# A change to a kernel

A Trainium2 kernel in raw Bass. Each change is traced through the code before it is run; then its result is given, and at the end why.

## The inputs

The reference program's inputs, by name, type and shape:

~~~text
x: float32 [2, 2048, 512]
cond_1024: float32 [2, 512]
L0_cond_Wm: float32 [512, 3072]
L0_cond_bm: float32 [3072]
L0_cond_Lam_re: float32 [128]
L0_cond_Lam_im: float32 [128]
L0_cond_B_re: float32 [128, 512]
L0_cond_B_im: float32 [128, 512]
L0_cond_C_re: float32 [512, 128]
L0_cond_C_im: float32 [512, 128]
L0_cond_D_diag: float32 [512]
L0_cond_log_step: float32 [128]
L0_cond_Wc: float32 [512, 1024]
L0_cond_bc: float32 [1024]
L0_cond_W1: float32 [512, 2048]
L0_cond_b1: float32 [2048]
L0_cond_W2: float32 [2048, 512]
L0_cond_b2: float32 [512]
L1_cond_ln_g: float32 [512]
L1_cond_ln_b: float32 [512]
L1_cond_Wg: float32 [512, 512]
L1_cond_bg: float32 [512]
L1_cond_Wb: float32 [512, 512]
L1_cond_bb: float32 [512]
L1_cond_Wqkv: float32 [1536, 512]
L1_cond_bqkv: float32 [1536]
L1_cond_Wp: float32 [512, 512]
L1_cond_bp: float32 [512]
L1_cond_W1: float32 [2048, 512]
L1_cond_b1: float32 [2048]
L1_cond_W2: float32 [512, 2048]
L1_cond_b2: float32 [512]
~~~

## The kernel

This version passes the check below. Parts that the changes do not touch are left out, as marked.

~~~python
import concourse.bass as bass
from concourse import mybir
from contextlib import ExitStack
B, L, D = 2, 2048, 512
OPERAND_STEP = 128
P = 128
KT = D // P
FF = 2048
FT = FF // P
HEADS, HD = 16, 32
HG = P // HD
NG = HEADS // HG
CH = 512
NCH = L // CH
TT = CH // P
# ... lines 16 to 22 left out
V_GAIN_A, V_SHIFT_A, V_GAIN_F, V_SHIFT_F, V_GAIN_1, V_SHIFT_1, V_GATE_A, V_GATE_F = range(8)
NV, NVC = 8, 7
# ... lines 25 to 46 left out
def ln_inverse(dve, root, mean2, var, inv, off, chain, at):
# ... lines 48 to 50 left out
    dve.wait_ge(chain, at + 2)
    dve.tensor_tensor(off[:, :], off[:, :], var[:, :], ALU.mult).then_inc(chain, 1)
    dve.wait_ge(chain, at + 3)
    dve.tensor_scalar(off[:, :], off[:, :], -0.5, 1.5, ALU.mult, ALU.add).then_inc(chain, 1)
    dve.wait_ge(chain, at + 4)
    dve.tensor_tensor(inv[:, :], inv[:, :], off[:, :], ALU.mult).then_inc(chain, 1)
    dve.wait_ge(chain, at + 5)
    dve.scalar_tensor_tensor(out=off[:, :], in0=mean2[:, :], scalar=-0.5, in1=inv[:, :], op0=ALU.mult, op1=ALU.mult).then_inc(chain, 1)
def wqkv_rows(a):
    return a["L1_cond_Wqkv"].rearrange("(m p j) k -> j p m k", p=P, j=3)
def prep_stage(nc, sb, sem, psum, a, ident, columns, s5, x, wgb, lent, vec_dram):
    wm = lent[:5] + [s5["y_first"]]
# ... lines 63 to 71 stand in the diff
    b_bar = sb("b_bar", [P, 2, D])
    tmp = sb("prep_tmp", [P, D])
    scr = sb("prep_scr", [P, 64])
    pow2 = sb("prep_pow2", [P, 1], I32)
    u, u_hi, u_lo, norm, prod, gate = (s5[n] for n in ("u", "u_hi0", "u_lo0", "norm", "prod", "gate"))
    c_in = [u[n][:, :].rearrange("d (k q) -> d k q", q=P) for n in range(2)]
    stats, moment = s5["stats"], s5["moment"]
    var, root, rough, square, inv, off = (s5[n] for n in ("var", "root", "rough", "square", "inv", "off"))
    ld_lam, ld_b, ld_cd, ld_cond, ld_row, ld_wc, ld_wgb = (sem(f"prep_ld_{n}") for n in ("lam", "b", "cd", "cond", "row", "wc", "wgb"))
    ld_wm = [sem(f"prep_ld_wm{n}") for n in range(2)]
    ident_ready = sem("ident_ready")
    cond_tp, cond_ready = sem("cond_tp"), sem("cond_ready")
    sec_ready, rows_copied = sem("sec_ready"), sem("rows_copied")
    gb_tp, gb_ready = sem("gb_tp"), sem("gb_ready")
# ... lines 86 to 100 stand in the diff
    def rows(v, n):
        return v.rearrange("(o n d) -> o n d", o=1, n=n)
    with nc.Block() as block:
        @block.sync
        def _(sp):
            def load_wm(n):
                sp.dma_start(wm[n][:, :, :], a["L0_cond_Wm"].rearrange("(k p) n -> p k n", p=P)[:, :, n * D:(n + 1) * D]).then_inc(ld_wm[n // 4], 16)
            sp.dma_start(cond[:, :], a["cond_1024"]).then_inc(ld_cond, 16)
            for n, name in enumerate(("Lam_re", "Lam_im", "log_step")):
# ... lines 110 to 112 left out
            for n, name in enumerate(("B_re", "B_im")):
                sp.dma_start(b_in[:, n, :], a["L0_cond_" + name]).then_inc(ld_b, 16)
            for n in range(2, 4):
                load_wm(n)
# ... lines 117 to 124 stand in the diff
            sp.dma_start(d_rows[:, :], a["L0_cond_D_diag"].rearrange("(k p) -> k p", p=P)).then_inc(ld_cd, 16)
            sp.dma_start(x[1][:, :, :], a["x"][1, 0:CH].rearrange("(t p) d -> p t d", p=P)).then_inc(ld_x[1], 16)
            for n, name in enumerate(("Wg", "Wb")):
                sp.dma_start(wgb[n][:, :, :], a["L1_cond_" + name].rearrange("(m p) k -> p m k", p=P)).then_inc(ld_wgb, 16)
            for n in range(4, 6):
# ... lines 130 to 153 stand in the diff
        @block.tensor
        def _(pe):
            def project(group):
                for k in range(KT):
# ... lines 158 to 173 stand in the diff
                mm = pe.transpose(psum[:, SMALL, k * B:(k + 1) * B], cond[:, k * P:(k + 1) * P], ident[0:B, 0:B])
            mm.then_inc(cond_tp, 1)
            pe.wait_ge(cond_ready, 1)
# ... lines 177 to 179 left out
            for part in range(2):
                for k in range(KT):
                    mm = pe.transpose(psum[:, BOTH + part, k * P:(k + 1) * P], b_bar[:, part, k * P:(k + 1) * P], ident[:, :])
                mm.then_inc(b_tp, 1)
            pe.wait_ge(ld_cd, 48)
            pe.transpose(psum[:, SECOND, 0:KT], d_rows[:, :], ident[0:KT, 0:KT]).then_inc(d_tp, 1)
            for n in range(2):
                for k in range(KT):
# ... lines 188 to 222 stand in the diff
                act.wait_ge(sec_ready, group + 1)
                act.activation(out, projection(group, n), ACT.Identity, bias=plus).then_inc(rows_copied, 1)
# ... lines 225 to 276 stand in the diff
            def link(instruction):
                done[0] += 1
                instruction.then_inc(chain, 1)
                dve.wait_ge(chain, done[0])
            used = [0]
            def col():
                used[0] += 1
                return scr[:, used[0] - 1:used[0]]
# ... lines 285 to 300 left out
            def sine_cosine(sine, cosine, x):
# ... lines 302 to 312 left out
                link(dve.tensor_scalar(j, j, MAGIC, None, ALU.subtract))
# ... lines 314 to 321 left out
                link(dve.scalar_tensor_tensor(out=sine, in0=s, scalar=q, in1=sine, op0=ALU.mult, op1=ALU.add))
                link(dve.tensor_tensor(cosine, s, t, ALU.mult))
                link(dve.scalar_tensor_tensor(out=cosine, in0=c, scalar=q, in1=cosine, op0=ALU.mult, op1=ALU.subtract))
# ... lines 325 to 337 stand in the diff
            link(dve.tensor_tensor(mag, lr, lr, ALU.mult))
            link(dve.scalar_tensor_tensor(out=mag, in0=li, scalar=li, in1=mag, op0=ALU.mult, op1=ALU.add))
            link(dve.reciprocal(mag, mag))
            link(dve.tensor_tensor(u, l_im, li, ALU.mult))
            link(dve.scalar_tensor_tensor(out=u, in0=l_re, scalar=lr, in1=u, op0=ALU.mult, op1=ALU.add))
            link(dve.tensor_tensor(c_re, u, mag, ALU.mult))
            link(dve.tensor_tensor(w, l_re, li, ALU.mult))
            link(dve.scalar_tensor_tensor(out=w, in0=l_im, scalar=lr, in1=w, op0=ALU.mult, op1=ALU.subtract))
            link(dve.tensor_tensor(c_im, w, mag, ALU.mult))
            dve.wait_ge(ld_b, 32)
            link(dve.tensor_scalar(tmp[:, :], b_in[:, 1, :], c_im, None, ALU.mult))
            link(dve.scalar_tensor_tensor(out=b_bar[:, 0, :], in0=b_in[:, 0, :], scalar=c_re, in1=tmp[:, :], op0=ALU.mult, op1=ALU.subtract))
# ... lines 350 to 360 left out
            def invert(c):
# ... lines 362 to 364 left out
                dve.scalar_tensor_tensor(out=square[:, :], in0=rough[:, :], scalar=-0.5, in1=rough[:, :], op0=ALU.mult, op1=ALU.mult).then_inc(inverse, 1)
                dve.wait_ge(inverse, INVERSE * c + 2)
                dve.tensor_tensor(square[:, :], square[:, :], var[:, :], ALU.mult).then_inc(inverse, 1)
                dve.wait_ge(inverse, INVERSE * c + 3)
                wait_count(dve, norm_ready, TT * c)
                dve.scalar_tensor_tensor(out=inv[:, :], in0=square[:, :], scalar=1.5, in1=rough[:, :], op0=ALU.add, op1=ALU.mult).then_inc(inverse, 1)
                dve.wait_ge(inverse, INVERSE * c + 4)
                dve.scalar_tensor_tensor(out=off[:, :], in0=moment[:, :, 0], scalar=-1.0, in1=inv[:, :], op0=ALU.mult, op1=ALU.mult).then_inc(inverse, 1)
            moments(0)
            invert(0)
            for n in range(2):
# ... lines 376 to 411 stand in the diff
    y, norm = ahead["y"], ahead["norm"]
    gate, turned = ahead["gate"], ahead["aux"]
    c_hi, c_lo = ([sb(f"s5_c_{part}{b}", [P, 2, D], F32R) for b in range(B)] for part in ("hi", "lo"))
    d_hi, d_lo = ([sb(f"s5_d_{part}{b}", [P, KT, P], F32R) for b in range(B)] for part in ("hi", "lo"))
    d_gated, stats, moment = s5["d_gated"], s5["stats"], s5["moment"]
    var, root, rough, square, inv, off = (s5[n] for n in ("var", "root", "rough", "square", "inv", "off"))
    u, prod = s5["u"], s5["prod"]
    u_hi, u_lo = ([s5[f"u_{part}0"], sb(f"u_{part}1", [P, KT, CH], F32R), ahead[f"u_{part}"]] for part in ("hi", "lo"))
    state = [sb(f"state{b}", [P, 2, CH]) for b in range(B)]
    s_hi, s_lo = ([sb(f"s_{part}{b}", [P, 2, CH], F32R) for b in range(B)] for part in ("hi", "lo"))
    x_ld, (y_ld, y_st) = s5["x_ld"], ([sem(f"s5_{n}{b}") for b in range(B)] for n in ("y_ld", "y_st"))
    whi_ready, wlo_dve, small_ld, w_ld = (ahead[n] for n in ("whi_ready", "wlo_dve", "small_ld", "w_ld"))
    w1_ld, y_first_ld, start = sem("s5_w1_ld"), sem("s5_y_first_ld"), sem("s5_start")
    chi_ready, clo_ready, dg_ready, dhi_ready, dlo_ready = (sem(f"s5_{n}") for n in ("chi", "clo", "dg", "dhi", "dlo"))
    stat, aggregated, var_ready, root_ready, inverse = (s5[n] for n in ("stat", "aggregated", "var_ready", "root_ready", "inverse"))
    norm_ready, tr_ready, u_ready, ulo_ready, cg_ready = (s5[n] for n in ("norm_ready", "tr_ready", "u_ready", "ulo_ready", "cg_ready"))
# ... lines 428 to 433 stand in the diff
        return x[c % B] if c < STEPS else y_first
    def rows(dram, c):
        at = c % B * L + c // B * CH
        return dram.rearrange("b l d -> (b l) d")[at:at + CH].rearrange("(t p) d -> p t d", p=P)
    def sync(sp):
        def load_x(c):
            sp.wait_ge(norm_ready, TT * (c - 1))
            sp.dma_start(x[c % B][:, :, :], rows(a["x"], c)).then_inc(x_ld[c % B], 16)
# ... lines 442 to 450 left out
        for piece, tile in enumerate(w1_stage[:2]):
            sp.dma_start(tile[:, :, :], a["L0_cond_W1"].rearrange("(k p) f -> p k f", p=P)[:, :, piece * D:(piece + 1) * D]).then_inc(w1_ld, 16)
        for c in range(STEPS):
# ... lines 454 to 457 left out
            if c == B + 1:
                sp.dma_start(y_first[:, :, :], rows(y_dram, 0)).then_inc(y_first_ld, 16)
            if c == STEPS - 1:
                sp.wait_ge(wlo_dve, 1)
# ... lines 462 to 467 stand in the diff
            pe.wait_ge(norm_ready, TT * (c + 1))
# ... lines 469 to 477 stand in the diff
            for k in range(KT):
                pe.wait_ge(ulo_ready, KT * c + k + 1)
                for n in range(2):
                    mm = split_matmuls(nc, psum[:, BU + 2 * (c % B) + n, :], s5["b_hi"][:, k, n * P:(n + 1) * P],
                                       s5["b_lo"][:, k, n * P:(n + 1) * P], u_hi[c % NU][:, k, :], u_lo[c % NU][:, k, :], k == 0, k == KT - 1)
            mm.then_inc(bu_ready, 1)
        def project_out(c, ts):
            b = c % B
            for t in ts:
# ... lines 487 to 497 left out
                for k in range(KT):
                    mm = split_matmuls(nc, out[:, k * P:(k + 1) * P], u_hi[c % NU][:, k, tok], u_lo[c % NU][:, k, tok],
                                       d_hi[b][:, k, :], d_lo[b][:, k, :], False, k == KT - 1)
# ... lines 501 to 506 stand in the diff
            turn(c + 1, (2, 3))
            if c > 0:
                project_out(c - 1, range(1, TT))
        project_out(STEPS - 1, range(TT))
    def scalar(act):
        def take_root(c):
            act.wait_ge(var_ready, c + 1)
            act.activation(root[:, :], var[:, :], ACT.Sqrt).then_inc(root_ready, 1)
        def normalise(c):
            act.wait_ge(inverse, INVERSE * (c + 1))
# ... lines 517 to 520 left out
        def modulate(c):
            gain, shift = (columns[:, v, :, c % B] for v in ((V_GAIN_A, V_SHIFT_A) if c < STEPS else (V_GAIN_F, V_SHIFT_F)))
# ... lines 523 to 530 left out
        def split_state(c):
            for n in range(2):
# ... lines 533 to 535 left out
                act.activation(s_hi[c % B][:, n, :], state[c % B][:, n, :], ACT.Copy).then_inc(shi_ready, 1)
        for b in range(B):
            for n in range(2):
                act.wait_ge(cg_ready, 2 * b + n + 1)
                act.activation(c_hi[b][:, n, :], prod[:, 2 * b + n, :], ACT.Copy).then_inc(chi_ready, 1)
        normalise(1)
# ... lines 542 to 548 stand in the diff
            if c == STEPS - 2:
                act.wait_ge(norm_ready, TT * STEPS)
                act.wait_ge(w1_ld, 32)
                act.activation(ahead["w1_hi"][:, :, :], w1_stage[0][:, :, :], ACT.Copy).then_inc(whi_ready, 1)
    def vector(dve):
# ... lines 554 to 568 left out
        def invert(c):
# ... lines 570 to 573 left out
            dve.wait_ge(inverse, INVERSE * c + 2)
            dve.tensor_tensor(square[:, :], square[:, :], var[:, :], ALU.mult).then_inc(inverse, 1)
            dve.wait_ge(inverse, INVERSE * c + 3)
            if c > 0:
                dve.wait_ge(norm_ready, TT * c)
            dve.scalar_tensor_tensor(out=inv[:, :], in0=square[:, :], scalar=1.5, in1=rough[:, :], op0=ALU.add, op1=ALU.mult).then_inc(inverse, 1)
            dve.wait_ge(inverse, INVERSE * c + 4)
            dve.scalar_tensor_tensor(out=off[:, :], in0=moment[:, :, 0], scalar=-1.0, in1=inv[:, :], op0=ALU.mult, op1=ALU.mult).then_inc(inverse, 1)
        def add_rows(c, t):
            b = c % B
            if t == 0:
# ... lines 585 to 590 stand in the diff
            dve.wait_ge(dg_ready, B)
            for b in range(B):
                for k in range(KT):
                    dve.tensor_scalar(d_hi[b][:, k, :], ident[:, :], d_gated[:, b, k:k + 1], None, ALU.mult).then_inc(dhi_ready, 1)
            for b in range(B):
                for k in range(KT):
                    dve.wait_ge(dhi_ready, KT * b + k + 1)
                    dve.scalar_tensor_tensor(out=d_lo[b][:, k, :], in0=ident[:, :], scalar=d_gated[:, b, k:k + 1],
                                             in1=d_hi[b][:, k, :].bitcast(F32), op0=ALU.mult, op1=ALU.subtract).then_inc(dlo_ready, 1)
# ... lines 600 to 604 left out
        for c in range(STEPS):
# ... lines 606 to 616 left out
            for n, (v, table) in enumerate(((re, cos), (im, sin), (im, cos), (re, sin))):
                dve.tensor_tensor(prod[:, n, :], v, table[:, :], ALU.mult).then_inc(prod_ready, 1)
            dve.wait_ge(prod_ready, 4 * (c + 1))
            for n, out in enumerate((re, im)):
                dve.wait_ge(turned_ready, 2 * c + n + 1)
                dve.tensor_tensor_scan(out, decay[:, :], turned[:, n, :], state[b][:, n, CH - 1:CH], ALU.mult, ALU.add).then_inc(scan_ready, 1)
# ... lines 623 to 625 left out
            for n, (v, table) in enumerate(((re, cos), (im, sin), (im, cos), (re, sin))):
                dve.tensor_tensor(prod[:, n, :], v, table[:, :], ALU.mult).then_inc(back_ready, 1)
# ... lines 628 to 633 stand in the diff
        def turn(c):
            for n, op in enumerate((ALU.add, ALU.subtract)):
# ... lines 636 to 639 left out
        def turn_back(c):
            for n, op in enumerate((ALU.subtract, ALU.add)):
# ... lines 642 to 650 left out
        def split_state(c):
            for n in range(2):
                pool.wait_ge(shi_ready, 2 * c + n + 1)
                pool.tensor_tensor(s_lo[c % B][:, n, :], state[c % B][:, n, :], s_hi[c % B][:, n, :].bitcast(F32), ALU.subtract).then_inc(slo_ready, 1)
# ... lines 655 to 660 left out
    def finished(engine):
        engine.wait_ge(cy_ready, TT * STEPS)
# ... lines 663 to 668 stand in the diff
        engine.wait_ge(ulo_ready, KT * (STEPS + 1))
    return {"sync": sync, "tensor": tensor, "scalar": scalar, "vector": vector, "gpsimd": gpsimd,
            "finished": finished, "stored": stored, "first_input": first_input}
def ffn_stage(nc, sb, sem, psum, a, ident, columns, state_space, ahead, w1_middle, later, stage, y_first, vec_dram, y_dram, z_dram):
# ... lines 673 to 682 left out
    norm = ahead["norm"]
# ... lines 684 to 689 left out
    root, inv, off, mean2, var, diff = (sb(f"ffn_ln_{n}", [P, TT]) for n in ("root", "inv", "off", "mean2", "var", "diff"))
    u_hi, u_lo, b1_rows = ahead["u_hi"], ahead["u_lo"], ahead["b1_rows"]
# ... lines 692 to 698 left out
    gate_ld, b1_tp, consts = (sem(f"ffn_{n}") for n in ("gate_ld", "b1_tp", "consts"))
    whi_pool, wlo_pool = sem("ffn_whi_pool"), sem("ffn_wlo_pool")
    stat, root_ready, ln_chain, norm_ready = (sem(f"ffn_{n}") for n in ("stat", "root", "ln_chain", "norm"))
    tr_ready, uhi_ready, u_ready, ulo_ready = (sem(f"ffn_{n}") for n in ("tr", "uhi", "u", "ulo"))
# ... lines 703 to 705 left out
    ACC, H, TR = 0, 4, 6
# ... lines 707 to 726 left out
        tile, before = held(w, p)
# ... lines 728 to 849 left out
        def back(i, b, following, last=False):
# ... lines 851 to 864 left out
    def scalar(act):
# ... lines 866 to 880 left out
        def split(i, b):
            c = 2 * i + b
            for k in range(KT):
                act.wait_ge(tr_ready, KT * c + k + 1)
                act.wait_ge(ulo_ready, KT * c + k + 1)
                gain, shift = (V_GAIN_1, V_SHIFT_1) if isinstance(i, int) and i == NCH else (V_GAIN_F, V_SHIFT_F)
                act.activation(u[k % 2][:, :], psum[:, TR + k % 2, :], ACT.Identity, scale=columns[:, gain, k, b:b + 1],
                               bias=columns[:, shift, k, b:b + 1]).then_inc(u_ready, 1)
# ... lines 889 to 900 left out
        def back(i, b, nxt, last=False):
# ... lines 902 to 972 left out
        def back(i, b, nxt, last=False):
# ... lines 974 to 1062 left out
def load_max_rows(sp, queries, neg_rows, signal):
    row = queries[3 * HD:3 * HD + 1, :, :].bitcast(F32).rearrange("o h (t r i) -> o (h t) r i", r=4, i=32)
    for r in range(4):
        sp.dma_start(row[:, :, r, :], neg_rows[32 * r:32 * r + HG * TT, :].bitcast(F32)).then_inc(signal, 16)
def qkv_stage(nc, sb, sem, psum, a, ident, columns, feed, ahead, w1_middle, later, wq, rows_0, first, z_dram, sum_dram, q_dram, k_dram, v_dram):
# ... lines 1068 to 1078 left out
    norm = sb("qkv_norm", [P, TT, D])
    u_hi, u_lo = ([ahead[f"u_{n}"], sb(f"qkv_u_{n}1", [P, KT, CH], F32R)] for n in ("hi", "lo"))
    u = [sb(f"qkv_u{n}", [P, CH]) for n in range(2)]
    stats = sb("qkv_stats", [P, TT, 6])
    root, inv, off, mean2, var, diff = (sb(f"qkv_ln_{n}", [P, TT]) for n in ("root", "inv", "off", "mean2", "var", "diff"))
# ... lines 1084 to 1096 left out
    stat, root_ready, ln_chain, norm_ready = (sem(f"qkv_{n}") for n in ("stat", "root", "ln_chain", "norm"))
    tr_ready, uhi_ready, u_ready, ulo_ready = (sem(f"qkv_{n}") for n in ("tr", "uhi", "u", "ulo"))
    o_ready, ohi_ready, olo_ready = sem("qk_ready"), sem("qk_hi_ready"), sem("qk_lo_ready")
    v_ready, v_copied = sem("v_ready"), sem("v_copied")
    TR, QK, V = 0, 4, 2
# ... lines 1102 to 1221 left out
        def take_root(c):
            act.wait_ge(stat, MOMENT_STEPS * (c + 1))
            act.activation(root[:, :], var[:, :], ACT.Sqrt).then_inc(root_ready, 1)
# ... lines 1225 to 1336 left out
def attention_stage(nc, sb, sem, psum, a, ident, spare, wp, later, first, q_dram, k_dram, v_dram, att_dram):
    R = 3 * HD
# ... lines 1339 to 1342 left out
    NPROB, NPAIR, NQ = 6, 5, 3
# ... lines 1344 to 1363 left out
    rows = sb("att_rows", [HG * TT, P], F32R)
# ... lines 1365 to 1367 left out
    inv = sb("den_inverse", [P, CH // HD])
# ... lines 1369 to 1442 left out
        for row in range(3):
# ... lines 1444 to 1630 left out
    def vector(dve):
# ... lines 1632 to 1658 left out
        def gather(g):
            count = GROUPS[g][0] // PAIRS
            dve.wait_ge(sums_ready, g + 1)
            slot = ring_slot()
# ... lines 1663 to 1670 left out
        def split_weight(k):
            slot = ring_slot()
# ... lines 1673 to 1768 left out
def project_stage(nc, sb, sem, psum, a, attention, later, vec_dram, att_dram, sum_dram, out):
# ... lines 1770 to 1774 left out
    gain = [sb(f"gain{b}", [P, D]) for b in range(B)]
    shift = [sb(f"shift{b}", [P, D]) for b in range(B)]
# ... lines 1777 to 1785 left out
    rough, inv = ([sb(f"p_{n}{b}", [P, TT]) for b in range(B)] for n in ("rough", "inv"))
# ... lines 1787 to 1790 left out
    var_ready, root_ready, inverse = sem("p_var_ready"), sem("p_root_ready"), sem("p_inverse")
# ... lines 1792 to 1794 left out
    INVERSE = 4
# ... lines 1796 to 1812 left out
        for previous, at in zip([None] + order, order):
# ... lines 1814 to 1852 left out
    def scalar(act):
        def take_root(count):
            act.wait_ge(var_ready, count + 1)
            act.activation(root[:, :], var[:, :], ACT.Sqrt).then_inc(root_ready, 1)
# ... lines 1857 to 1860 left out
        def move(i, b, tiles=range(TT)):
# ... lines 1862 to 1886 left out
    def vector(dve):
# ... lines 1888 to 1893 left out
        def scale(i, b, t):
# ... lines 1895 to 1960 left out
        def finish(i, b, tiles=range(TT)):
# ... lines 1962 to 1973 left out
def cond_seq_kernel(nc, a, out):
    with ExitStack() as whole:
        used = []
        def sem(name):
            used.append(nc.alloc_semaphore(name))
            return used[-1]
        def scope(stack):
            def sb(name, shape, dtype=F32):
                return stack.enter_context(nc.sbuf_tensor(name, list(shape), dtype))
            return sb
        psum = whole.enter_context(nc.psum_tensor("psum", [P, 8, CH], F32))
        sb = scope(whole)
        ident = sb("ident", [P, P])
        columns = sb("columns", [P, NVC, KT, B])
# ... lines 1988 to 1990 left out
        vec_dram = scratch("vec_rows", [NV, B, D])
# ... lines 1992 to 2000 left out
        v_st = [nc.alloc_semaphore(f"v_st{n}") for n in range(2)]
# ... lines 2002 to 2008 left out
        with ExitStack() as block_0:
            first = {**first_tiles(scope(block_0)), "v_st": v_st}
        with ExitStack() as weights:
            keep = scope(weights)
            w1_stage = [raw_weight] + [keep(f"w1_stage{n}", [P, KT, D]) for n in (1, 2)]
# ... lines 2014 to 2020 left out
            lent = [tile[:, :, :] for tile in y + [ahead["norm"]] + lent]
            with ExitStack() as state_space:
                own = scope(state_space)
                s5 = {n: own(f"s5_{n}", [P, CH]) for n in ("cos", "sin", "decay")}
# ... lines 2025 to 2028 left out
                s5.update({n: own(f"ln_{n}", [P, TT]) for n in ("var", "root", "rough", "square", "inv", "off")})
                own("s5_pad", [P, OPERAND_STEP - 3 * HD])
                s5["u"] = [own(f"u{n}", [P, CH]) for n in range(2)]
                for part in ("hi", "lo"):
# ... lines 2033 to 2039 stand in the diff
                    prep_stage(nc, scope(stage), sem, psum, a, ident, columns, s5, x, w1_stage[1:], lent, vec_dram)
                ahead.update({n: sem(f"ahead_{n}") for n in ("whi_ready", "wlo_dve", "small_ld")})
                ahead["w_ld"] = [sem(f"ahead_w_ld{n}") for n in range(2)]
                with ExitStack() as stage:
                    one = s5_stage(nc, scope(stage), sem, psum, a, ident, columns, s5, x, ahead, w1_stage, y_first, vec_dram, y_dram)
            with ExitStack() as pieces:
# ... lines 2046 to 2048 left out
                with ExitStack() as stage:
                    two = ffn_stage(nc, scope(stage), sem, psum, a, ident, columns, one, ahead, w1_middle, later, w1_stage, y_first,
# ... lines 2051 to 2054 left out
            with nc.Block() as block:
                @block.sync
                def _(sp):
# ... lines 2058 to 2060 left out
                def _(pe):
# ... lines 2062 to 2064 left out
                def _(act):
# ... lines 2066 to 2068 left out
                def _(dve):
# ... lines 2070 to 2072 left out
                def _(pool):
# ... lines 2074 to 2087 left out
        with ExitStack() as stage:
            five = project_stage(nc, scope(stage), sem, psum, a, four, later, vec_dram, att_dram, sum_dram, out)
            with nc.Block() as block:
                @block.sync
                def _(sp):
# ... lines 2093 to 2095 left out
                def _(pe):
# ... lines 2097 to 2099 left out
                def _(act):
# ... lines 2101 to 2103 left out
                def _(dve):
# ... lines 2105 to 2107 left out
                def _(pool):
# ... lines 2109 to 2128 left out
~~~

## The check

Each version is built for the chip and then run in the instruction-level simulator with its race detector on. The run must end, and the outputs must be finite and agree with the reference within bounds. A version can fail by a data race, a semaphore race, a deadlock, NaN or inf, wrong values, a read of memory that it has not written, or a refusal by the build. The simulator fills memory that was never written with NaN and refuses most reads of bytes that still belong to an earlier tile.

## Change 1, to the kernel above

~~~diff
--- before.py
+++ after.py
@@ -63,9 +63,10 @@
     wc = [s5["raw_weight"], sb("wc", [P, KT, D])]
     cond = sb("cond", [B, D])
     cond_t = sb("cond_t", [P, KT, B])
-    ln_gb = sb("ln_gb", [B, 2, D])
     mod = sb("mod", [B, 10, D])
-    vec = sb("vec", [B, NV, D])
+    vec = sb("vec", [B, 3, D])
+    table = sb("prep_table", [P, 4, CH // 2])
+    late, radius = s5["late"], sb("radius", [P, 1])
     d_rows = sb("d_rows", [KT, P])
     lam = sb("lam", [P, 3])
     b_in = sb("b_in", [P, 2, D])
@@ -86,15 +87,16 @@
     d_tp, d_copied = sem("d_tp"), sem("d_copied")
     chain = sem("prep_chain")
     bbar_ready, c_tp, b_tp, c_copied, b_hi, b_lo = (sem(n) for n in ("bbar_ready", "c_tp", "b_tp", "c_copied", "prep_b_hi", "prep_b_lo"))
-    vec_ready, col_tp, col_ready = sem("vec_ready"), sem("col_tp"), sem("col_ready")
-    gate_stored, vec_stored, ld_x = sem("gate_stored"), sem("vec_stored"), [sem(f"prep_ld_x{b}") for b in range(B)]
-    gate_ld, x_ld = s5["gate_ld"], s5["x_ld"]
+    vectors_tp, vectors_ready, angle_ready, table_ready = (sem(n) for n in ("vectors_tp", "vectors_ready", "angle_ready", "table_ready"))
+    gate_stored, ld_x = sem("gate_stored"), [sem(f"prep_ld_x{b}") for b in range(B)]
+    gate_ld, x_ld, late_ld = s5["gate_ld"], s5["x_ld"], s5["late_ld"]
     stat, aggregated, var_ready, root_ready, inverse = (s5[n] for n in ("stat", "aggregated", "var_ready", "root_ready", "inverse"))
     norm_ready, tr_ready, u_ready, ulo_ready, cg_ready = (s5[n] for n in ("norm_ready", "tr_ready", "u_ready", "ulo_ready", "cg_ready"))
     TURNED, BOTH, FIRST, THIRD, SMALL, SECOND, COLS = 0, 2, 4, 5, 6, 7, 64
     GROUPS = ((0, 1, 2, 3), (8, 9), (4, 5, 6, 7))
     BANK = (FIRST, THIRD, SECOND)
     INVERSE = 5
+    GAIN, SHIFT, GATE = range(3)
     def projection(group, n):
         at = GROUPS[group].index(n) * 32
         return psum[at:at + B, BANK[group], :]
@@ -117,8 +119,6 @@
             for b in range(B):
                 for at, n, name in ((0, 6, "L0_cond_bm"), (6, 2, "L0_cond_bc"), (8, 1, "L1_cond_bg"), (9, 1, "L1_cond_bb")):
                     sp.dma_start(mod[b:b + 1, at:at + n, :], rows(a[name], n)).then_inc(ld_row, 16)
-                for at, name in enumerate(("L1_cond_ln_g", "L1_cond_ln_b")):
-                    sp.dma_start(ln_gb[b:b + 1, at:at + 1, :], rows(a[name], 1)).then_inc(ld_row, 16)
             sp.dma_start(x[0][:, :, :], a["x"][0, 0:CH].rearrange("(t p) d -> p t d", p=P)).then_inc(ld_x[0], 16)
             for n, name in enumerate(("C_re", "C_im")):
                 sp.dma_start(c_in[n], a["L0_cond_" + name].rearrange("(k d) p -> d k p", d=P)).then_inc(ld_cd, 16)
@@ -130,24 +130,40 @@
                 load_wm(n)
             for n in range(2):
                 sp.dma_start(wc[n][:, :, :], a["L0_cond_Wc"].rearrange("(k p) n -> p k n", p=P)[:, :, n * D:(n + 1) * D]).then_inc(ld_wc, 16)
-            sp.wait_ge(rows_copied, 4)
-            sp.dma_start(vec_dram[V_GATE_A], vec[:, V_GATE_A, :]).then_inc(gate_stored, 16)
+            sp.wait_ge(rows_copied, 3)
+            sp.dma_start(vec_dram[V_GATE_A], vec[:, GATE, :]).then_inc(gate_stored, 16)
             sp.wait_ge(gate_stored, 16)
             for b in range(B):
                 sp.dma_start(gate[b][:, :], vec_dram[V_GATE_A, b:b + 1, :].broadcast_to((P, D))).then_inc(gate_ld, 16)
             sp.wait_ge(norm_ready, TT)
             sp.dma_start(x[0][:, :, :], a["x"][0, CH:2 * CH].rearrange("(t p) d -> p t d", p=P)).then_inc(x_ld[0], 16)
-            sp.wait_ge(vec_ready, 1)
-            sp.dma_start(vec_dram[0:V_GATE_A].rearrange("v b d -> b v d"), vec[:, 0:V_GATE_A, :]).then_inc(vec_stored, 16)
-            sp.dma_start(vec_dram[V_GATE_F], vec[:, V_GATE_F, :]).then_inc(vec_stored, 16)
+            sp.wait_ge(gb_tp, 2 * KT)
+            for b in range(B):
+                for at, name in ((2, "L1_cond_ln_g"), (3, "L1_cond_ln_b")):
+                    sp.dma_start(late[32 + b:33 + b, at:at + 1, :], rows(a[name], 1)).then_inc(late_ld, 16)
             sp.wait_ge(gate_ld, 16 * B)
-            sp.wait_ge(vec_stored, 32)
         @block.gpsimd
         def _(pool):
             pool.memset(ident[:, :], 0.0).then_inc(ident_ready, 1)
             pool.wait_ge(ident_ready, 1)
             pool.affine_select(out=ident[:, :], in_=ident[:, :], compare_op=ALU.not_equal, fill=1.0, base=0,
                                pattern=[[-1, P]], channel_multiplier=1).then_inc(ident_ready, 1)
+            cos, sin, decay, tables = s5["cos"], s5["sin"], s5["decay"], 2
+            pool.memset(decay[:, :], 1.0).then_inc(table_ready, 1)
+            pool.wait_ge(angle_ready, 1)
+            pool.wait_ge(table_ready, 1)
+            pool.tensor_scalar(decay[:, :], decay[:, :], radius[:, :], None, ALU.mult).then_inc(table_ready, 1)
+            s = 1
+            while s < CH:
+                w_re, w_im = cos[:, s - 1:s], sin[:, s - 1:s]
+                for n, (v, w) in enumerate(((cos, w_re), (sin, w_im), (cos, w_im), (sin, w_re))):
+                    pool.tensor_scalar(table[:, n, 0:s], v[:, 0:s], w, None, ALU.mult).then_inc(table_ready, 1)
+                pool.wait_ge(table_ready, tables + 4)
+                pool.tensor_tensor(cos[:, s:2 * s], table[:, 0, 0:s], table[:, 1, 0:s], ALU.subtract).then_inc(table_ready, 1)
+                pool.tensor_tensor(sin[:, s:2 * s], table[:, 2, 0:s], table[:, 3, 0:s], ALU.add).then_inc(table_ready, 1)
+                pool.wait_ge(table_ready, tables + 6)
+                tables += 6
+                s *= 2
             for k in range(KT):
                 pool.wait_ge(u_ready, 2 * (k + 1))
                 pool.tensor_tensor(u_lo[:, k, :], u[k % 2][:, :], u_hi[:, k, :].bitcast(F32), ALU.subtract).then_inc(ulo_ready, 1)
@@ -158,16 +174,10 @@
                     for n in GROUPS[group]:
                         w = wm[n] if n < 6 else (wc[n - 6] if n < 8 else wm[n - 8])
                         pe.matmul(projection(group, n), cond_t[:, k, :], w[:, k, :], start=(k == 0), stop=False)
-                pe.wait_ge(ld_row, 16 * 6 * B)
+                pe.wait_ge(ld_row, 16 * 4 * B)
                 for n in GROUPS[group]:
                     mm = pe.matmul(projection(group, n), ident[0:B, 0:B], mod[:, n, :], start=False, stop=True)
                 mm.then_inc(sec_ready, 1)
-            def turn_vectors(vectors):
-                for v in vectors:
-                    for k in range(KT):
-                        at = COLS + (v * KT + k) * B
-                        mm = pe.transpose(psum[:, SMALL, at:at + B], vec[:, v, k * P:(k + 1) * P], ident[0:B, 0:B])
-                mm.then_inc(col_tp, 1)
             pe.wait_ge(ident_ready, 2)
             pe.wait_ge(ld_cond, 16)
             for k in range(KT):
@@ -188,35 +198,40 @@
                     mm = pe.transpose(psum[:, TURNED + n, k * P:(k + 1) * P], c_in[n][:, k, :], ident[:, :])
                 mm.then_inc(c_tp, 1)
             pe.wait_ge(rows_copied, 3)
-            turn_vectors((V_GAIN_A, V_SHIFT_A, V_GATE_A))
-            pe.wait_ge(norm_ready, TT)
-            pe.wait_ge(c_copied, 2)
-            pe.wait_ge(ld_wgb, 32)
-            pe.wait_ge(b_hi, 2)
-            pe.wait_ge(b_lo, 2)
-            for j in range(2 * KT):
-                if j % 2 == 0:
-                    k = j // 2
-                    if k >= 2:
-                        pe.wait_ge(u_ready, 2 * (k - 1))
-                    for t in range(TT):
-                        mm = pe.transpose(psum[:, TURNED + k % 2, t * P:(t + 1) * P], norm[:, t, k * P:(k + 1) * P], ident[:, :])
-                    mm.then_inc(tr_ready, 1)
+            for v in range(3):
+                for k in range(KT):
+                    at = COLS + (v * KT + k) * B
+                    mm = pe.transpose(psum[:, SMALL, at:at + B], vec[:, v, k * P:(k + 1) * P], ident[0:B, 0:B])
+            mm.then_inc(vectors_tp, 1)
+            def turn_gb(j):
                 if j >= 2:
                     pe.wait_ge(gb_ready, j - 1)
                 for m in range(KT):
                     mm = pe.transpose(psum[:, BOTH + j % 2, m * P:(m + 1) * P],
                                       wgb[j // KT][:, m, (j % KT) * P:(j % KT + 1) * P], ident[:, :])
                 mm.then_inc(gb_tp, 1)
+            pe.wait_ge(ld_wgb, 32)
+            pe.wait_ge(b_hi, 2)
+            pe.wait_ge(b_lo, 2)
+            turn_gb(0)
+            turn_gb(1)
+            pe.wait_ge(norm_ready, TT)
+            pe.wait_ge(c_copied, 2)
+            for k in range(KT):
+                if k >= 2:
+                    pe.wait_ge(u_ready, 2 * (k - 1))
+                for t in range(TT):
+                    mm = pe.transpose(psum[:, TURNED + k % 2, t * P:(t + 1) * P], norm[:, t, k * P:(k + 1) * P], ident[:, :])
+                mm.then_inc(tr_ready, 1)
+                if k < KT - 1:
+                    turn_gb(2 * k + 2)
+                    turn_gb(2 * k + 3)
             pe.wait_ge(gb_ready, 2 * KT)
             project(1)
             pe.wait_ge(ld_wm[1], 32)
             pe.wait_ge(ld_wc, 32)
             pe.wait_ge(d_copied, 1)
             project(2)
-            pe.wait_ge(vec_ready, 1)
-            pe.wait_ge(col_ready, 2)
-            turn_vectors(range(V_GAIN_F, V_GATE_A))
         @block.scalar
         def _(act):
             def take_row(group, n, out, plus):
@@ -225,52 +240,47 @@
             def take_root(c):
                 act.wait_ge(var_ready, c + 1)
                 act.activation(root[:, :], var[:, :], ACT.Sqrt).then_inc(root_ready, 1)
-            def take_columns(first, last):
-                at = [COLS + v * KT * B for v in (first, last + 1)]
+            def take_columns(first, last, v):
+                at = [COLS + n * KT * B for n in (v, v + last + 1 - first)]
                 act.activation(columns[:, first:last + 1, :, :], psum[:, SMALL, at[0]:at[1]].rearrange("p (v k b) -> p v k b", k=KT, b=B),
-                               ACT.Copy).then_inc(col_ready, 1)
+                               ACT.Copy).then_inc(vectors_ready, 1)
             act.wait_ge(cond_tp, 1)
             act.activation(cond_t[:, :, :], psum[:, SMALL, 0:KT * B].rearrange("p (k b) -> p k b", b=B), ACT.Copy).then_inc(cond_ready, 1)
-            take_row(0, 0, vec[:, V_SHIFT_A, :], 0.0)
-            take_row(0, 1, vec[:, V_GAIN_A, :], 1.0)
-            take_row(0, 2, vec[:, V_GATE_A, :], 0.0)
-            take_row(0, 3, mod[:, 3, :], 0.0)
+            take_row(0, 0, vec[:, SHIFT, :], 0.0)
+            take_row(0, 1, vec[:, GAIN, :], 1.0)
+            take_root(0)
+            take_row(0, 2, vec[:, GATE, :], 0.0)
             for n in range(2):
                 act.wait_ge(b_tp, n + 1)
                 act.activation(s5["b_hi"][:, :, n * P:(n + 1) * P], psum[:, BOTH + n, :].rearrange("p (k s) -> p k s", s=P),
                                ACT.Copy).then_inc(b_hi, 1)
-            take_root(0)
+            act.wait_ge(inverse, INVERSE)
+            for t in range(TT):
+                act.activation(norm[:, t, :], x[0][:, t, :], ACT.Identity, scale=inv[:, t:t + 1], bias=off[:, t:t + 1]).then_inc(norm_ready, 1)
             for n, times in enumerate((2.0, -2.0)):
                 act.wait_ge(c_tp, n + 1)
                 act.activation(s5["c"][:, n, :], psum[:, TURNED + n, :], ACT.Copy, scale=times).then_inc(c_copied, 1)
-            act.wait_ge(inverse, INVERSE)
-            for t in range(TT):
-                act.activation(norm[:, t, :], x[0][:, t, :], ACT.Identity, scale=inv[:, t:t + 1], bias=off[:, t:t + 1]).then_inc(norm_ready, 1)
-            act.wait_ge(col_tp, 1)
-            take_columns(V_GAIN_A, V_SHIFT_A)
-            take_columns(V_GATE_A, V_GATE_A)
-            act.wait_ge(col_ready, 2)
+            act.wait_ge(vectors_tp, 1)
+            take_columns(V_GAIN_A, V_SHIFT_A, GAIN)
+            take_columns(V_GATE_A, V_GATE_A, GATE)
+            take_root(1)
+            act.wait_ge(vectors_ready, 2)
             act.wait_ge(c_copied, 2)
-            take_root(1)
             gain, shift = columns[:, V_GAIN_A, :, 0], columns[:, V_SHIFT_A, :, 0]
-            for j in range(2 * KT):
-                if j % 2 == 0:
-                    k = j // 2
-                    act.wait_ge(tr_ready, k + 1)
-                    if k >= 2:
-                        act.wait_ge(ulo_ready, k - 1)
-                    act.activation(u[k % 2][:, :], psum[:, TURNED + k % 2, :], ACT.Identity, scale=gain[:, k:k + 1], bias=shift[:, k:k + 1]).then_inc(u_ready, 1)
-                    act.activation(u_hi[:, k, :], psum[:, TURNED + k % 2, :], ACT.Identity, scale=gain[:, k:k + 1], bias=shift[:, k:k + 1]).then_inc(u_ready, 1)
-                act.wait_ge(gb_tp, j + 1)
-                act.activation(wm[j // KT][:, j % KT, :], psum[:, BOTH + j % 2, :], ACT.Copy).then_inc(gb_ready, 1)
+            for k in range(KT):
+                act.wait_ge(tr_ready, k + 1)
+                if k >= 2:
+                    act.wait_ge(ulo_ready, k - 1)
+                act.activation(u[k % 2][:, :], psum[:, TURNED + k % 2, :], ACT.Identity, scale=gain[:, k:k + 1], bias=shift[:, k:k + 1]).then_inc(u_ready, 1)
+                act.activation(u_hi[:, k, :], psum[:, TURNED + k % 2, :], ACT.Identity, scale=gain[:, k:k + 1], bias=shift[:, k:k + 1]).then_inc(u_ready, 1)
+            act.wait_ge(gb_tp, 2 * KT)
+            take_row(0, 3, late[0:B, 3, :], 0.0)
             for n in (8, 9):
-                take_row(1, n, mod[:, n, :], 0.0)
-            take_row(2, 4, mod[:, 4, :], 1.0)
-            take_row(2, 6, mod[:, 6, :], 1.0)
-            take_row(2, 7, mod[:, 7, :], 0.0)
-            take_row(2, 5, vec[:, V_GATE_F, :], 0.0)
-            act.wait_ge(col_tp, 2)
-            take_columns(V_GAIN_F, V_SHIFT_1)
+                take_row(1, n, late[32:32 + B, n - 8, :], 0.0)
+            take_row(2, 4, late[0:B, 0, :], 1.0)
+            take_row(2, 6, late[0:B, 1, :], 1.0)
+            take_row(2, 7, late[0:B, 2, :], 0.0)
+            take_row(2, 5, late[64:64 + B, 0, :], 0.0)
         @block.vector
         def _(dve):
             done = [0]
@@ -325,13 +335,15 @@
             x_in = s5["x"]
             cos, sin, decay = s5["cos"], s5["sin"], s5["decay"]
             dve.wait_ge(ld_lam, 48)
-            dt, x, r, l_re, l_im, c_re, c_im, mag, u, w = (col() for _ in range(10))
+            r = radius[:, :]
+            dt, x, l_re, l_im, c_re, c_im, mag, u, w = (col() for _ in range(9))
             lr, li = lam[:, 0:1], lam[:, 1:2]
             exponential(dt, lam[:, 2:3])
             link(dve.tensor_tensor(x, lr, dt, ALU.mult))
             exponential(r, x)
             link(dve.tensor_tensor(x, li, dt, ALU.mult))
             sine_cosine(sin[:, 0:1], cos[:, 0:1], x)
+            dve.sem_inc(angle_ready, 1)
             link(dve.tensor_tensor(l_re, r, cos[:, 0:1], ALU.mult))
             link(dve.tensor_tensor(l_im, r, sin[:, 0:1], ALU.mult))
             link(dve.tensor_scalar(l_re, l_re, 1.0, None, ALU.subtract))
@@ -376,36 +388,25 @@
                 dve.wait_ge(b_hi, n + 1)
                 dve.tensor_tensor(s5["b_lo"][:, :, n * P:(n + 1) * P], psum[:, BOTH + n, :].rearrange("p (k s) -> p k s", s=P),
                                   s5["b_hi"][:, :, n * P:(n + 1) * P].bitcast(F32), ALU.subtract).then_inc(b_lo, 1)
+            def take_gb(j):
+                dve.wait_ge(gb_tp, j + 1)
+                dve.tensor_copy(wm[j // KT][:, j % KT, :], psum[:, BOTH + j % 2, :]).then_inc(gb_ready, 1)
+            dve.wait_ge(sec_ready, 1)
+            take_gb(0)
+            take_gb(1)
             dve.wait_ge(d_tp, 1)
             dve.tensor_copy(s5["d"][:, :], psum[:, SECOND, 0:KT]).then_inc(d_copied, 1)
             moments(1)
+            take_gb(2)
+            take_gb(3)
             invert(1)
-            dve.memset(decay[:, :], 1.0).then_inc(chain, 1)
-            done[0] += 1
-            dve.wait_ge(chain, done[0])
-            link(dve.tensor_scalar(decay[:, :], decay[:, :], r, None, ALU.mult))
-            s = 1
-            while s < CH:
-                w_re, w_im = cos[:, s - 1:s], sin[:, s - 1:s]
-                link(dve.tensor_scalar(tmp[:, 0:s], sin[:, 0:s], w_im, None, ALU.mult))
-                link(dve.scalar_tensor_tensor(out=cos[:, s:2 * s], in0=cos[:, 0:s], scalar=w_re, in1=tmp[:, 0:s], op0=ALU.mult, op1=ALU.subtract))
-                link(dve.tensor_scalar(tmp[:, 0:s], sin[:, 0:s], w_re, None, ALU.mult))
-                link(dve.scalar_tensor_tensor(out=sin[:, s:2 * s], in0=cos[:, 0:s], scalar=w_im, in1=tmp[:, 0:s], op0=ALU.mult, op1=ALU.add))
-                s *= 2
-            dve.wait_ge(ld_row, 16 * 6 * B)
-            dve.wait_ge(rows_copied, 6)
-            link(dve.tensor_tensor(vec[:, V_GAIN_1, :], mod[:, 8, :], ln_gb[:, 0, :], ALU.mult))
-            link(dve.tensor_tensor(mod[:, 8, :], mod[:, 8, :], ln_gb[:, 1, :], ALU.mult))
-            link(dve.tensor_tensor(vec[:, V_SHIFT_1, :], mod[:, 8, :], mod[:, 9, :], ALU.add))
+            for j in range(KT, 2 * KT):
+                take_gb(j)
             dve.wait_ge(gate_ld, 16 * B)
             dve.wait_ge(c_copied, 2)
             for b in range(B):
                 for n in range(2):
                     dve.tensor_tensor(prod[:, 2 * b + n, :], s5["c"][:, n, :], gate[b][:, :], ALU.mult).then_inc(cg_ready, 1)
-            dve.wait_ge(rows_copied, 10)
-            link(dve.tensor_tensor(vec[:, V_GAIN_F, :], mod[:, 6, :], mod[:, 4, :], ALU.mult))
-            link(dve.tensor_tensor(mod[:, 7, :], mod[:, 7, :], mod[:, 4, :], ALU.mult))
-            dve.tensor_tensor(vec[:, V_SHIFT_F, :], mod[:, 7, :], mod[:, 3, :], ALU.add).then_inc(vec_ready, 1)
 def s5_stage(nc, sb, sem, psum, a, ident, columns, s5, x, ahead, w1_stage, y_first, vec_dram, y_dram):
     STEPS = B * NCH
     NU, INVERSE = 3, 5
@@ -428,6 +429,9 @@
     bu_ready, prod_ready, turned_ready, scan_ready = (sem(f"s5_{n}") for n in ("bu", "prod", "turned", "scan"))
     back_ready, state_ready, shi_ready, slo_ready = (sem(f"s5_{n}") for n in ("back", "state", "shi", "slo"))
     cy_ready, y_ready = sem("s5_cy"), sem("s5_y")
+    late, late_ld = s5["late"], s5["late_ld"]
+    vec_ready, vec_stored, col_tp, col_ready, late_made = (sem(n) for n in ("vec_ready", "vec_stored", "col_tp", "col_ready", "late_made"))
+    LATE_ROWS, LATE_TURN = 2, 4
     cos, sin, decay = s5["cos"], s5["sin"], s5["decay"]
     TR, BU, CY = 0, 2, 6
     def chunk_in(c):
@@ -462,6 +466,11 @@
                 sp.dma_start(w1_stage[0][:, :, :], a["L0_cond_W2"].rearrange("(f p) d -> p f d", p=P)[:, 0:KT, :]).then_inc(w_ld[0], 16)
             if c > 0:
                 store(c - 1)
+            if c == LATE_TURN:
+                sp.wait_ge(vec_ready, 1)
+                sp.dma_start(vec_dram[V_GATE_F], late[64:64 + B, 0, :]).then_inc(vec_stored, 16)
+                sp.dma_start(vec_dram[V_GAIN_1], late[32:32 + B, 2, :]).then_inc(vec_stored, 16)
+                sp.dma_start(vec_dram[V_SHIFT_1], late[32:32 + B, 3, :]).then_inc(vec_stored, 16)
         store(STEPS - 1)
     def tensor(pe):
         def turn(c, ks):
@@ -469,9 +478,21 @@
             for k in ks:
                 if KT * c + k >= 2:
                     pe.wait_ge(u_ready, 2 * (KT * c + k - 1))
+                if c == LATE_TURN + 1 and k == 1:
+                    pe.wait_ge(col_ready, 1)
                 for t in range(TT):
                     mm = pe.transpose(psum[:, TR + k % 2, t * P:(t + 1) * P], norm[:, t, k * P:(k + 1) * P], ident[:, :])
                 mm.then_inc(tr_ready, 1)
+        def turn_vectors(c):
+            pe.wait_ge(vec_ready, 1)
+            pe.wait_ge(u_ready, 2 * KT * (c + 1))
+            for n, (row, slot) in enumerate(((0, 1), (0, 2), (32, 2), (32, 3))):
+                if n > 0:
+                    pe.wait_ge(col_tp, n)
+                for k in range(KT):
+                    at = (n * KT + k) * B
+                    mm = pe.transpose(psum[:, TR + 1, at:at + B], late[row:row + B, slot, k * P:(k + 1) * P], ident[row:row + B, row:row + B])
+                mm.then_inc(col_tp, 1)
         def project_in(c):
             if c >= B:
                 pe.wait_ge(back_ready, 4 * (c - 1))
@@ -501,6 +522,8 @@
                 mm.then_inc(cy_ready, 1)
         for c in range(STEPS):
             project_in(c)
+            if c == LATE_TURN:
+                turn_vectors(c)
             turn(c + 1, (0, 1))
             if c > 0:
                 project_out(c - 1, (0,))
@@ -542,7 +565,13 @@
         for c in range(STEPS):
             if c + 2 <= STEPS:
                 take_root(c + 2)
+            if c == LATE_TURN:
+                act.wait_ge(col_tp, 4)
+                act.activation(columns[:, V_GAIN_F:V_SHIFT_1 + 1, :, :],
+                               psum[:, TR + 1, 0:4 * KT * B].rearrange("p (v k b) -> p v k b", k=KT, b=B), ACT.Copy).then_inc(col_ready, 1)
             modulate(c + 1)
+            if c == LATE_TURN:
+                act.wait_ge(col_ready, 1)
             if c + 2 <= STEPS:
                 normalise(c + 2)
             split_state(c)
@@ -585,6 +614,19 @@
                 dve.wait_ge(y_ld[b], 16 * (c // B + 1))
             dve.wait_ge(cy_ready, TT * c + t + 1)
             dve.tensor_tensor(y[b][:, t, :], psum[:, CY + t % 2, :], y[b][:, t, :], ALU.add).then_inc(y_ready, 1)
+        def make_vectors():
+            scale_f, scale_c, shift_c, shift_f = (late[0:B, n, :] for n in range(4))
+            gamma, beta, ln_g, ln_b = (late[32:32 + B, n, :] for n in range(4))
+            dve.wait_ge(late_ld, 32 * B)
+            dve.tensor_tensor(scale_c, scale_c, scale_f, ALU.mult).then_inc(late_made, 1)
+            dve.tensor_tensor(shift_c, shift_c, scale_f, ALU.mult).then_inc(late_made, 1)
+            dve.tensor_tensor(ln_g, gamma, ln_g, ALU.mult).then_inc(late_made, 1)
+            dve.tensor_tensor(ln_b, gamma, ln_b, ALU.mult).then_inc(late_made, 1)
+            dve.wait_ge(late_made, 4)
+            dve.tensor_tensor(shift_c, shift_c, shift_f, ALU.add).then_inc(late_made, 1)
+            dve.tensor_tensor(ln_b, ln_b, beta, ALU.add).then_inc(late_made, 1)
+            dve.wait_ge(late_made, 6)
+            dve.sem_inc(vec_ready, 1)
         def gate_outputs():
             for b in range(B):
                 dve.tensor_tensor(d_gated[:, b, :], s5["d"][:, :], columns[:, V_GATE_A, :, b], ALU.mult).then_inc(dg_ready, 1)
@@ -628,6 +670,8 @@
             if c > 0:
                 for t in range(1, TT):
                     add_rows(c - 1, t)
+            if c == LATE_ROWS:
+                make_vectors()
         for t in range(TT):
             add_rows(STEPS - 1, t)
     def gpsimd(pool):
@@ -663,6 +707,7 @@
         engine.wait_ge(y_ready, TT * STEPS)
         engine.wait_ge(shi_ready, 2 * STEPS)
         engine.wait_ge(slo_ready, 2 * STEPS)
+        engine.wait_ge(vec_stored, 48)
     def stored(engine, b):
         engine.wait_ge(y_st[b], 16 * NCH)
     def first_input(engine):
@@ -2033,7 +2078,8 @@
                     s5[f"u_{part}0"] = own(f"u_{part}0", [P, KT, CH], F32R)
                 s5["prod"] = own("prod", [P, 4, CH])
                 s5.update({"norm": ahead["norm"], "gate": ahead["gate"], "x": x, "y_first": y_first, "raw_weight": raw_weight})
-                s5["gate_ld"], s5["x_ld"] = sem("s5_gate_ld"), [sem(f"s5_x_ld{b}") for b in range(B)]
+                s5["gate_ld"], s5["x_ld"], s5["late_ld"] = sem("s5_gate_ld"), [sem(f"s5_x_ld{b}") for b in range(B)], sem("late_ld")
+                s5["late"] = w1_stage[2]
                 s5.update({n: sem(f"s5_{n}") for n in ("stat", "aggregated", "var_ready", "root_ready", "inverse",
                                                        "norm_ready", "tr_ready", "u_ready", "ulo_ready", "cg_ready")})
                 with ExitStack() as stage:
~~~

### Trace

1. Hunks in order.
 - Prep tiles: `ln_gb` goes, `vec` shrinks to 3 rows, `table`, `radius` and the alias `late` arrive.
 - Prep semaphores: four leave, four arrive, plus `late_ld`.
 - SP: `ln_g`/`ln_b` go to `late[32+b, 2:4]` after `gb_tp`; the gate is stored after 3 rows; the bulk `vec_dram` store goes.
 - Pool: builds `cos`, `sin`, `decay`.
 - PE: `turn_gb` is interleaved, with banks 2 and 3 drained by DVE; one vector turn remains.
 - ACT: reordered, late rows written into `late`.
 - DVE: `take_gb`, with the table loop and vector products removed.
 - s5: `make_vectors` at c=2; `turn_vectors` and three stores at c=4; `finished` gains `vec_stored`.
 - Top level: `late = w1_stage[2]`.

2. Space. `ln_gb` was 4096 bytes per partition and `vec` loses 5 × 2048. `table` adds 4 × 256 × 4 = 4096 and `radius` one small column. Prep shrinks by about 10 KiB.

3. Does `late` overwrite live data? Prep receives `w1_stage[1:]`, so `wgb[1]` is `w1_stage[2]`, which is `late`. Its readers are `turn_gb(4..7)`. ACT's first late row follows `act.wait_ge(gb_tp, 2 * KT)`, and the SP loads follow `sp.wait_ge(gb_tp, 2 * KT)`. Eight `turn_gb` calls give 8. ACT writes partitions 32–33 in slots 0–1, the DMA slots 2–3, so the bytes are disjoint. In s5 the printed W1 loads use `w1_stage[:2]` and the W2 load slot 0; slot 2 is not touched.

4. Pool tables. The memset makes `table_ready` 1 and the decay product makes it 2. Trip s=1 issues four products, waits for 6, issues two combines, waits for 8; `tables` becomes 8. Trip s=16, the fifth, starts at 26, waits for 30 and 32. The last trip, s=256, starts at 50, waits for 54 and 56; it fills `cos[:, 256:512]` from `table[:, n, 0:256]`, exactly `CH // 2`. The products are cos·re, sin·im, cos·im, sin·re, combined by subtract and add: the old recurrence. Column 0 and `radius` come from DVE through `link`, which waits after each operation, so `dve.sem_inc(angle_ready, 1)` follows completion. DVE later reads only column 0 while Pool writes from column 1 on. All operands are SBUF, so GpSimd's lack of PSUM access, as the Trainium skill's PSUM page gives it, is respected.

5. Could the prep reorder deadlock? ACT's `take_root(0)` waits for `var_ready` 1, from DVE's `moments(0)`, which precedes the `b_hi` waits on DVE. ACT then supplies `b_hi`, `norm` and `c`. PE passes `rows_copied` 3, `b_hi` 2 and `b_lo` 2 and issues `turn_gb(0)` and `(1)` without a `gb_ready` wait. DVE drains these, copies `d`, runs `moments(1)`, and that frees ACT's `take_root(1)`. PE needs `norm_ready` 4 and `c_copied` 2, both before `take_root(1)` on ACT. `turn_gb(2)` and `(3)` need `gb_ready` 1 and 2, already given. `invert(1)` needs root 2 and `norm_ready` 4. `turn_gb(4)` and `(5)` need 3 and 4, given by `take_gb(2)` and `(3)`. k=2 needs `u_ready` 2, from ACT after `take_root(1)`. Pool's `ulo_ready` comes after the tables, which need only `angle_ready`. No cycle.

6. Are banks and lent tiles free? Bank 2 for `turn_gb(2)` waits for `gb_ready` 1, and so on by parity; first use follows the `b_hi` and `b_lo` readers. `take_gb` writes `wm[0]` and `wm[1]` after `sec_ready` 1, so `project(0)` has read them. `wm[2]` is `norm`; ACT has passed `sec_ready` 1 in `take_row` before normalising. Bank 4 still holds row 3 when `take_row(0, 3)` reads it, since groups 1 and 2 use banks 5 and 7, and bank 7 waits for `d_copied`.

7. Row counts. `ld_row` now has four loads per b, 128 in all, and PE waits for 16·4·2 = 128. Rows 0, 1 and 2 fill SHIFT, GAIN, GATE before `rows_copied` 3. `take_columns` reads vectors 0–1 and 2 at 64 + 8v. Both match the transposes.

8. Vector algebra in s5. Slots at partition 0: scale_f (row 4), scale_c (row 6), shift_c (row 7), shift_f (row 3). At partition 32: gamma, beta, ln_g, ln_b. Products, then `late_made` 4, then sums, then 6, reproduce the removed formulas. Each operand pair starts in one quadrant. `late_ld` gets four DMAs, 64, and the wait is 32·2 = 64.

9. Is the ACT write of `late` ordered before DVE's read? No semaphore names it; the prep Block ends between. ACT's many later signals also stand before c=2 ends on DVE.

10. `turn_vectors` at c=4 waits for `u_ready` 40 = 2·4·5, all readers of bank 1 through chunk 4. The Trainium skill's PSUM page says that two row tiles may not write one bank at once; here each vector waits for the previous `col_tp`. The operand at partition 32 pairs with `ident[32:34, 32:34]`, a true identity block. ACT copies 4·4·2 = 32 columns into vectors 2–5 in order gain_F, shift_F, gain_1, shift_1. PE's next write to bank 1, chunk 5 k=1, waits for `col_ready` 1. ACT's wait for `col_tp` 4 needs PE only through `project_in(4)`, whose `back_ready` 12 and chunk-4 inputs are earlier. `vec_ready` comes from DVE at c=2, so SP's wait at c=4 resolves.

11. Does anyone miss a row in `vec_dram`? GATE_A, GATE_F, GAIN_1 and SHIFT_1 are stored; GAIN_A, SHIFT_A, GAIN_F and SHIFT_F no longer are. Printed users of the latter four read `columns`. The loads of `gain` and `shift` in the project stage are left out.

12. Reuse of `w1_stage[2]` after s5: the stores read `late`, and `finished` waits for `vec_stored` 48 = 3·16. Whether the FFN's SP calls it before refilling that slot or loading the gate is left out. FFN's own tiles reuse s5 space, which already calls for `finished`.

13. Weighing. Six semaphores are net new against the 256 on the core, of which some are reserved; the total cannot be formed. The riskiest new access is the partition-32 transpose into bank 1, closed by `col_tp`, `u_ready` 40 and `col_ready`; next is the reuse of `late`, closed by `gb_tp` 8 and `vec_stored`. No printed fault stands, so a pass is forecast, the residue being a race at the hidden FFN loads.

Verdict before the run: it passes the check (chance of passing: 77 in 100).

### Result

The version passed the check. It also gave the right result on a Trainium2 chip.

## Why change 1 passed

A near version failed with a data race:

~~~text
PsumBankConflict: PSUM bank conflict (core 0): PE WRITE(psum) and the earlier PE WRITE(psum) both use PSUM bank 1, partitions 0-31, and nothing orders them: the earlier instruction is PE instruction #539 and engine PE is only synchronized with PE instructions through #471. PSUM collision: two Tensor Engine matmuls from different row tiles (stationary operands at SBUF partitions 0 and 32, tiling mode 32x128) write the same PSUM bank quadrant (partitions 0-127 and 0-127) without ordering. The PE array runs different row tiles of one tiling mode concurrently; on trn2 this is NRT error 1004 (PSUM_COLLISION) at 4 or more fp32 columns per matmul and silently wrong sums at 1-2 columns.
[cut]
~~~

From that version to this one:

~~~diff
--- before.py
+++ after.py
@@ -488,8 +488,10 @@
             pe.wait_ge(u_ready, 2 * KT * (c + 1))
             for n, (row, slot) in enumerate(((0, 1), (0, 2), (32, 2), (32, 3))):
+                if n > 0:
+                    pe.wait_ge(col_tp, n)
                 for k in range(KT):
                     at = (n * KT + k) * B
                     mm = pe.transpose(psum[:, TR + 1, at:at + B], late[row:row + B, slot, k * P:(k + 1) * P], ident[row:row + B, row:row + B])
-            mm.then_inc(col_tp, 1)
+                mm.then_inc(col_tp, 1)
         def project_in(c):
             if c >= B:
@@ -565,5 +567,5 @@
                 take_root(c + 2)
             if c == LATE_TURN:
-                act.wait_ge(col_tp, 1)
+                act.wait_ge(col_tp, 4)
                 act.activation(columns[:, V_GAIN_F:V_SHIFT_1 + 1, :, :],
                                psum[:, TR + 1, 0:4 * KT * B].rearrange("p (v k b) -> p v k b", k=KT, b=B), ACT.Copy).then_inc(col_ready, 1)
~~~

The easiest place to break was the new `turn_vectors` in the s5 stage. Its four vectors go through `pe.transpose` into one bank, `psum[:, TR + 1, ...]`, bank 1. The first two read `late` from partition 0 and the last two from partition 32. Those are different row tiles of the array.

The rule that decides it stands in the message and on the Trainium skill's PSUM page: different row tiles may not write one bank at once, and software must order them. Program order on the tensor queue does not.

What orders them is `pe.wait_ge(col_tp, n)` under `if n > 0`, together with `mm.then_inc(col_tp, 1)` moved inside the loop over vectors. At n = 2 the tensor engine waits until both partition-0 vectors have completed. ACT then waits for `col_tp` 4 and copies 32 columns.

The near version had one increment after all vectors and no wait between them. Its message names bank 1 and stationary operands at partitions 0 and 32, likely the boundary between the second and third vector, since only there does the row change. Each transpose writes 2 columns, the width at which the message gives silently wrong sums on trn2; no chip run of that version is shown.

The trace in hindsight. The forecast was right. Step 10 decided it: it found the partition-32 transposes into bank 1 and named the per-vector `col_tp` wait that separates the row tiles. The recount holds: `u_ready` 2·4·5 = 40, `back_ready` 4·3 = 12, 4·4·2 = 32 columns, table waits 6 and 8, 30 and 32, 54 and 56, `ld_row` 8·16 = 128, and ten semaphores added less four removed.

Step 6 takes `wm[2]` as `norm`, which rests on the unprinted length of `y`. Step 9 leans on an order at the end of the Block that no printed line shows. Steps 11 and 12 left the project and FFN loads open. The passing run and the chip's right result settle these for this version.

To carry over. When a change lets transposes or matmuls of one tiling mode whose stationary operands start at different partitions (here 0 and 32) write the same PSUM bank quadrant, look for a completion wait or an explicit drain between them on the tensor engine itself; issue order there does not separate row tiles.
